# A change to a kernel

A Trainium2 kernel in raw Bass for eight cores. Each change is traced through the code before it is run; then its result is given, and at the end why.

## The inputs

From the reference program:

~~~python
kernel_name = 'mk_adj_preln_d4_adj_r2_3b94be'
~~~

The reference program's inputs, by name, type and shape, before any split over the cores:

~~~text
x: float32 [8, 1024, 128]
adj: int32 [1024, 1024]
L0_gnn_Ws: float32 [128, 64]
L0_gnn_Wt: float32 [128, 64]
L0_gnn_Wc: float32 [128, 128]
L1_gnn_Wq: float32 [128, 128]
L1_gnn_Wk: float32 [128, 128]
L1_gnn_Wv: float32 [128, 128]
L1_gnn_Wo: float32 [128, 128]
L1_gnn_bo: float32 [128]
L2_gnn_W: float32 [128, 128]
L2_gnn_a: float32 [256, 1]
L2_gnn_node_weights: float32 [1024]
L2_gnn_node_bias: float32 [1024]
L2_gnn_ln_gamma: float32 [128]
L2_gnn_ln_beta: float32 [128]
L3_gnn_W: float32 [128, 128]
L3_gnn_a: float32 [256, 1]
~~~

## The kernel

This version passes the check below. Parts that the changes do not touch are left out, as marked.

~~~python
from contextlib import ExitStack
import numpy as np
import concourse.bass as bass
from concourse import mybir
from concourse.alu_op_type import AluOpType as ALU
ACT = mybir.ActivationFunctionType
F32, F16, BF16, I32 = mybir.dt.float32, mybir.dt.float16, mybir.dt.bfloat16, mybir.dt.int32
CORES = 8
P = 128
N = 1024
D = 128
T = N // P
HT = T // 2
HALF = N // 2
HEADS = 4
DH = D // HEADS
# ... lines 17 to 19 left out
ALPHA = 0.2
SPLIT = 64.0
VSCALE = 256.0
SHIFT = 1024.0
PBIAS = float(8 * np.log(2.0))
WK = 3
S2_BANK = 3
ACC_BANK = 5
ACC1_BANK = 7
SPARE_BANK = 5
# ... lines 30 to 47 stand in the diff
        sched.extend(items)
    def s1(layer, u, t, *key_halves):
        return [("S1", layer, u, t, kh) for kh in key_halves]
    put(("LN", 0, 0), ("LN", 0, 1), ("NR", 0, 0), ("T", 0, 0), ("QK", 0, 0, 0), ("QK", 0, 1, 0))
    put(("NR", 0, 1), ("MASK", 0), ("SET1",), ("QL", 0, 0, 0), ("T", 0, 1), ("TURN", 0), ("QK", 0, 1, 1), ("MASK", 1))
    put(*s1(0, 0, 0, 0), ("MASK", 2), *s1(0, 0, 1, 0), ("TURN", 1), *s1(0, 0, 2, 0), ("TURN", 2), ("MASK", 3))
    put(*s1(0, 0, 3, 0), ("TURN", 3), *s1(0, 0, 0, 1), *s1(0, 0, 1, 1), *s1(0, 0, 2, 1), ("V", 0, 0), *s1(0, 0, 3, 1))
    put(("QK", 0, 0, 1), ("QL", 0, 1, 0), ("WARM", 2, 7), ("M", 0, 0), ("QL", 0, 1, 1), ("VL", 0, 0), ("WARM", 4, 7))
    put(("QL", 0, 0, 1))
    put(("MASK", HT))
    steps = 2 * T
    beside = {s: [] for s in range(steps + LAG)}
# ... lines 60 to 69 left out
    for s in range(steps + LAG):
        if s < steps:
            put(("S2", 0, s), ("EXP", 0, s))
        put(*beside[s])
        if 1 <= s <= steps:
            put(("LO", 0, s - 1))
        if s >= LAG:
            put(("AV", 0, s - LAG))
        if s - LAG in (T - 1, 2 * T - 1):
# ... lines 79 to 90 stand in the diff
    waiting += [("M", 1, 2 * HEADS - 1)]
    steps = HT * 2 * HEADS
    half = steps // 2
# ... lines 94 to 100 stand in the diff
            put(("S2", 1, s), ("EXP", 1, s))
        owed += S1_RATE
        rows = []
# ... lines 104 to 110 stand in the diff
        if 1 <= s <= steps:
            put(("LO", 1, s - 1))
        if s >= LAG:
            put(("AV", 1, s - LAG))
        put(*rows)
        if s >= LAG and (s - LAG) % HT == HT - 1:
            put(("OUT", 1, (s - LAG) // HT))
        put(*beside[s])
    put(("WARM", 6), ("G", 2, 0, 0, 0), ("G", 2, 0, 1, 0), ("OT", 1), ("WARM", 3))
    put(("G", 2, 0, 2, 0), ("G", 2, 0, 3, 0), ("WO", 1), ("N2", 0))
    for layer in (2, 3):
        g = [[[("G", layer, hf, t, kh) for t in range(HT)] for kh in range(2)] for hf in range(2)]
# ... lines 123 to 136 stand in the diff
        beside[HT + 2] += [("CB", layer, 1)]
        if layer == 2:
            beside[T + 4] += [("ELU", 0)]
            beside[T + 5] += [("LN", 3, 0)]
            beside[T + 6] += [("NR", 3, 0)]
# ... lines 142 to 148 stand in the diff
                put(("OUT", layer, (s - LAG) // T))
# ... lines 150 to 161 stand in the diff
    return WORK.index(item)
# ... lines 163 to 169 stand in the diff
MASKED = [item for item in SCHEDULE if item[0] == "ZM"]
def nth_masked(layer, s):
    same = [x for x in MASKED if (x[1:] in DVE_MASK) == ((layer, s) in DVE_MASK)]
    return same.index(("ZM", layer, s)) + 1
def acc_place(hf, n):
    if n < 3:
        return (ACC_BANK if hf == 0 else ACC_BANK + 2), n * VW
    return ACC_BANK + 1, hf * VW
def tiles_of(hf):
    return slice(hf * HT, (hf + 1) * HT)
def cols_of(hf):
    return slice(hf * HALF, (hf + 1) * HALF)
def tile_cols(t):
    return slice(t * P, (t + 1) * P)
def build(nc, x, adj, w, out):
    with ExitStack() as ctx:
        def sb(name, shape, dt=F32):
            return ctx.enter_context(nc.sbuf_tensor(name, shape, dt))
        def sem(name):
            return ctx.enter_context(nc.semaphore(name))
        x_sb = sb("x_sb", [P, T, D])
        adj_sb = sb("adj_sb", [P, T, N], I32)
        mask_a = sb("mask_a", [P, T, N], BF16)
        mask_t = sb("mask_t", [P, T, N], BF16)
        ident_f = sb("ident_f", [P, P])
        ident_b = sb("ident_b", [P, P], BF16)
        ident_h = sb("ident_h", [P, P], F16)
# ... lines 197 to 225 left out
        junk_g = sb("junk_g", [P, 2, HALF], BF16)
# ... lines 227 to 230 left out
        p_lo = sb("p_lo", [P, PLACES, 2 * HALF], F16)
        rec = sb("rec", [P, HT])
        raw = hn
        scaled = sb("scaled", [P, HT, D])
        offset = sb("offset", [P, 2, HT])
        v2 = sb("v2", [P, T, VW])
        v3 = sb("v3", [P, T, VW])
        ident_s1 = sb("ident_s1", [P, P])
# ... lines 239 to 246 stand in the diff
        z, zm, p_gat = later(0, 2), later(2, 2), later(4, 2)
        d_all = later(6)
        hp, neg = (later(7)[:, i].rearrange("p (t d) -> p t d", d=D) for i in range(2))
        bank = ctx.enter_context(nc.psum_tensor("bank", [P, 8, HALF], F32))
        x_in = [sem(f"x_in{hf}") for hf in range(2)]
        w_in = [sem(f"w_in{layer}") for layer in range(4)]
        w0_in = {name: sem(f"w0_in_{name}") for name in ("q0", "k0", "v0")}
        adj_in = [sem(f"adj_in{k}") for k in range(T)]
        out_done = sem("out_done")
        idents, blank, rows_set = sem("idents"), sem("blank"), sem("rows_set")
        consts = sem("consts")
        folded, shift_ready = sem("folded"), sem("shift_ready")
        stat_s, var_ready, eps_s, rstd_ready, ln_ready = (
            sem("stat_s"), sem("var_ready"), sem("eps_s"), sem("rstd_ready"), sem("ln_ready"))
        stat2_s, var2_ready, eps2_s, rstd2_ready, offset_ready, n2_ready, scaled_s, v2_ready = (
            sem("stat2_s"), sem("var2_ready"), sem("eps2_s"), sem("rstd2_ready"), sem("offset_ready"), sem("n2_ready"),
            sem("scaled_s"), sem("v2_ready"))
        wk_full = sem("wk_full")
        h_ready = sem("h_ready")
        hi_ready, qk_ready, v_hi, v_lo = sem("hi_ready"), sem("qk_ready"), sem("v_hi"), sem("v_lo")
        raw_ready, v3_ready = sem("raw_ready"), sem("v3_ready")
        st_in = [[[sem(f"st_{name}{h}_{hf}") for hf in range(2)] for h in range(HEADS)] for name in "qk"]
        masked, turned_out = sem("masked"), sem("turned_out")
        s1_done, m_row = sem("s1_done"), sem("m_row")
        s2_full, exp_done = sem("s2_full"), sem("exp_done")
        lo_dve, lo_pool, av_done = sem("lo_dve"), sem("lo_pool"), sem("av_done")
        rec_s, x_out = sem("rec_s"), sem("x_out")
        rec1_s, o_ready, ot_ready, bias_in, wo_out = (
            sem("rec1_s"), sem("o_ready"), sem("ot_ready"), sem("bias_in"), sem("wo_out"))
        gate_s = sem("gate_s")
# ... lines 277 to 283 stand in the diff
                eng.wait_ge(x_in[hf], 16)
            elif layer == 2:
                eng.wait_ge(wo_out, nth("WO", hf))
            else:
                eng.wait_ge(x_out, {1: 0, 3: 2}[layer] + hf + 1)
        def wait_released(eng, kind, *at):
            if kind == "T":
                eng.wait_ge(h_ready, nth(kind, *at))
            elif kind == "QK":
                eng.wait_ge(qk_ready, nth("QL", *at))
            elif kind == "V" and at[0] < 2:
                eng.wait_ge(v_lo, nth("VL", *at))
            elif kind == "V" and at[0] == 2:
                eng.wait_ge(raw_ready, at[1] + 1)
            elif kind == "V":
                eng.wait_ge(v3_ready, at[1] + 1)
            elif kind == "TURN":
                eng.wait_ge(turned_out, nth(kind, *at))
            elif kind == "S1":
                eng.wait_ge(s1_done, nth(kind, *at))
            elif kind == "M":
                eng.wait_ge(m_row, nth(kind, *at))
            elif kind == "OT":
                eng.wait_ge(ot_ready, nth(kind, *at))
            elif kind == "WO":
                eng.wait_ge(wo_out, nth(kind, *at))
            elif kind == "SA":
# ... lines 311 to 316 stand in the diff
                eng.wait_ge(folded, 2)
        def work_bank(*item):
            return bank[:, HELD_BANK[item] if item in HELD_BANK else ROTATED.index(item) % WK]
        def wait_low(eng, layer, s):
            if low_cols(layer, s, True):
                eng.wait_ge(lo_dve, nth_low(layer, s, True))
# ... lines 323 to 329 stand in the diff
            return steps[n][1:] if n >= 0 else None
        def place(layer, s, places):
            return ((2 * T if layer % 2 else 0) + s) % places
        def s2_bank(layer, s):
            return bank[:, S2_BANK + s % 2] if layer == 0 else \
                bank[:, S2_BANK + s % 2 * 2:S2_BANK + s % 2 * 2 + 2]
        block = ctx.enter_context(nc.Block())
        @block.sync
        def _(sp):
# ... lines 339 to 349 left out
            def stack(i, hf, h):
                sp.wait_ge(qk_ready, nth("QL", 1, i, hf))
                high, low, dst = high1[i], low1[i], (st_q, st_k)[i]
                rows = slice(h * DH, (h + 1) * DH)
# ... lines 354 to 375 left out
        def _(pe):
            def take(*item):
                if item not in HELD_BANK:
                    n = ROTATED.index(item)
                    if n >= WK:
                        wait_released(pe, *ROTATED[n - WK])
                return work_bank(*item)
            def transpose_rows(layer, hf):
                bk = take("T", layer, hf)
                for n in range(HT):
                    pe.wait_ge(ln_ready, HT * (nth("NR", layer, hf) - 1) + n + 1)
                    last = pe.transpose(bk[:, tile_cols(n)], hn[:, hf * HT + n], ident_f[:])
                last.then_inc(wk_full, 1)
            def project_qk(layer, i, hf):
# ... lines 390 to 396 left out
                pe.matmul(bk, weight[:], h_t[:, cols_of(hf)], start=True, stop=True).then_inc(wk_full, 1)
            def project_v(layer, hf):
# ... lines 399 to 408 left out
                last.then_inc(wk_full, 1)
            def turn_mask(k):
# ... lines 411 to 414 left out
                last.then_inc(wk_full, 1)
            def query_scores(layer, u, t, kh):
                bk = take("S1", layer, u, t, kh)
                if layer == 0:
                    pe.wait_ge(qk_ready, nth("QL", 0, 0, u))
                    pe.wait_ge(hi_ready, nth("QK", 0, 1, kh))
                    pe.matmul(bk, q_a[:, tile_cols(u * HT + t)], k_a[:, cols_of(kh)], start=True, stop=True)\
                        .then_inc(wk_full, 1)
                else:
                    hf, h = divmod(u, HEADS)
                    if u < 3:
                        pe.wait_ge(hi_ready, max(nth("QK", 1, 0, hf), nth("QK", 1, 1, kh)))
                        rows = slice(h * DH, (h + 1) * DH)
                        q, k = high1[0][rows], high1[1][rows]
                    else:
                        pe.wait_ge(st_in[0][h][hf], 3 * 16)
                        pe.wait_ge(st_in[1][h][kh], 3 * 16)
                        q, k = st_q[h][0:S1_ROW1], st_k[h][0:S1_ROW1]
                    pe.matmul(bk, q[:, tile_cols(hf * HT + t)], k[:, cols_of(kh)], start=True, stop=True)\
                        .then_inc(wk_full, 1)
            def maxima_row(layer, u):
                bk = take("M", layer, u)
                row = S1_ROW0 if layer == 0 else S1_ROW1
                pe.wait_ge(s1_done, max(nth("S1", layer, u, t, 1) for t in range(HT)))
# ... lines 439 to 441 left out
                last.then_inc(wk_full, 1)
            def key_scores(layer, s):
                dst = s2_bank(layer, s)
                if s >= 2:
                    pe.wait_ge(exp_done, nth("EXP", layer, s - 2))
                pe.wait_ge(rows_set, layer + 1)
                if layer == 0:
                    hf, kt = divmod(s, T)
                    pe.wait_ge(qk_ready, max(nth("QL", 0, 1, kh) for kh in range(2)))
                    pe.wait_ge(qk_ready, nth("QL", 0, 0, hf))
                    pe.wait_ge(m_row, nth("M", 0, hf))
# ... lines 453 to 457 left out
                else:
                    u, j = divmod(s, HT)
                    hf, h = divmod(u, HEADS)
                    pe.wait_ge(m_row, nth("M", 1, u))
                    if s == 0:
                        pe.wait_ge(qk_ready, nth("QL", 1, 1, 1))
                    if s == 1:
                        pe.wait_ge(v_lo, nth("VL", 1, 1))
# ... lines 466 to 473 left out
            def weigh_values0(s):
                hf, kt = divmod(s, T)
                pe.wait_ge(v_lo, nth("VL", 0, kt // HT))
                pe.wait_ge(exp_done, nth("EXP", 0, s))
                wait_low(pe, 0, s)
                at = place(0, s, PLACES)
                if s == 0:
                    pe.wait_ge(qk_ready, nth("QL", 0, 0, 1))
                for n in range(HT):
# ... lines 483 to 487 left out
                    pe.matmul(bank[:, bk, col:col + VW], hi, v0[:, kt, 0:VW], start=first, stop=False,
                              skip_group_check=True)
                    pe.matmul(bank[:, bk, col:col + D], hi, v0[:, kt, VW:], start=False, stop=False,
                              skip_group_check=True)
                    last = pe.matmul(bank[:, bk, col:col + VW], lo, v0[:, kt, 0:VW], start=False, stop=(kt == T - 1),
                                     skip_group_check=True)
                last.then_inc(av_done, 1)
            def weigh_values1(s):
                u, j = divmod(s, HT)
                h = u % HEADS
                pe.wait_ge(v_lo, nth("VL", 1, j // 2))
                pe.wait_ge(exp_done, nth("EXP", 1, s))
# ... lines 500 to 507 stand in the diff
                    for n in range(HT):
                        cols = slice(i * HALF + n * P, i * HALF + (n + 1) * P)
                        pe.matmul(bank[:, ACC1_BANK, n * width:(n + 1) * width], p_hi[:, at, cols], v1[:, h, kt],
                                  start=(kt == 0 and n == 0), stop=False, skip_group_check=True)
                        last = pe.matmul(bank[:, ACC1_BANK, n * width:n * width + DH + 1], p_lo[:, at, cols],
                                         v1[:, h, kt, 0:DH + 1], start=False, stop=(kt == T - 1),
                                         skip_group_check=True)
                last.then_inc(av_done, 1)
            def turn_heads(hf):
# ... lines 517 to 520 left out
                last.then_inc(wk_full, 1)
            def project_heads(hf):
                bk = take("WO", hf)
                pe.wait_ge(ot_ready, nth("OT", hf))
# ... lines 525 to 527 left out
                last.then_inc(wk_full, 1)
            def fold_weights():
# ... lines 530 to 536 left out
                pe.matmul(bk[:, D + 2:D + 4], w_sb["vt2"][:], w_s2[:, 0:2], start=False, stop=True,
                          skip_group_check=True).then_inc(wk_full, 1)
            def sum_vectors():
                bk = take("FOLD2")
                pe.wait_ge(folded, 1)
                pe.matmul(bk[:, 0:6], ones_f[:], w_s2[:], start=True, stop=True).then_inc(wk_full, 1)
            def score_columns(layer, hf):
                bk = take("SC", layer, hf)
                pe.wait_ge(folded, 1)
                pe.wait_ge(h_ready, nth("T", layer, hf))
                pair = w_s2[:, 4:6] if layer == 2 else w_s3[:]
                for n in range(HT):
                    last = pe.matmul(bk[:, 2 * n:2 * n + 2], h_t[:, tile_cols(hf * HT + n)], pair, start=(n == 0),
                                     stop=(n == HT - 1), skip_group_check=True)
                last.then_inc(wk_full, 1)
            def spread_s2(layer, hf):
                bk = take("SB", layer, hf)
# ... lines 554 to 560 stand in the diff
                    last = pe.matmul(bk[:, tile_cols(n)], s2_h[:, t:t + 1].to_broadcast([P, P]), ident_h[:],
                                     start=(n == 0), stop=(n == HT - 1), skip_group_check=True)
                last.then_inc(wk_full, 1)
            def spread_s1(layer, hf):
                bk = take("SA", layer, hf)
                pe.wait_ge(sv_ready, nth("SV", layer, hf))
                for n in range(HT):
# ... lines 568 to 573 stand in the diff
                if hf == 1:
                    pe.wait_ge(g_done, nth("G", layer, 1, HT - 1, 0))
                for n in range(HT):
                    last = pe.matmul(bank[:, S2_BANK + hf, tile_cols(n)], c_col[:, hf, n:n + 1].to_broadcast([P, P]),
                                     ident_h[:], start=(n == 0), stop=(n == HT - 1), skip_group_check=True)
                last.then_inc(cb_full, 1)
            def weigh_values(layer, s):
                hf, kt = divmod(s, T)
                if hf == 0:
                    pe.wait_ge(v2_ready if layer == 2 else v3_ready, kt // HT + 1)
                if s == T:
                    pe.wait_ge(g_done, nth("G", layer, 1, HT - 1, 1))
                pe.wait_ge(p_done, nth("EXP", layer, s) - nth("EXP", 2, 0) + 1)
                values = v2 if layer == 2 else v3
                for n in range(HT):
# ... lines 589 to 593 left out
                    bk, col = acc_place(hf, n)
                    first = kt == 0 and n in (0, 3) and not (hf == 1 and n == 3)
                    last = pe.matmul(bank[:, bk, col:col + VW], p_gat[:, s % 4, tile_cols(n)], values[:, kt],
                                     start=first, stop=(kt == T - 1), skip_group_check=True)
                last.then_inc(av_done, 1)
            pe.wait_ge(idents, 1)
            for _ in range(WARM_UP):
                pe.matmul(bank[:, ACC1_BANK, 0:P], ident_b[:], ident_b[:], start=True, stop=True)
# ... lines 602 to 607 stand in the diff
                elif kind == "QK":
                    project_qk(*at)
                elif kind == "V":
                    project_v(*at)
                elif kind == "TURN":
                    turn_mask(*at)
                elif kind == "S1":
                    query_scores(*at)
                elif kind == "M":
# ... lines 617 to 630 left out
                elif kind == "FOLD":
                    fold_weights()
                elif kind == "FOLD2":
                    sum_vectors()
                elif kind == "SB":
                    spread_s2(*at)
                elif kind == "SA":
                    spread_s1(*at)
                elif kind == "SC":
# ... lines 640 to 647 stand in the diff
                act.wait_ge(wk_full, use_no(*item) + 1)
                return work_bank(*item)
            def negative_rows(layer, hf):
                act.wait_ge(var_ready, nth("LN", layer, hf))
                for n in range(HT):
                    t = hf * HT + n
                    act.activation(hn[:, t], x_sb[:, t], ACT.Identity, bias=mean_var[:, hf, n, 0:1], scale=-1.0)\
                        .then_inc(ln_ready, 1)
            def rectify(layer, hf):
                bk = full("T", layer, hf)
                sign = -1.0 if (layer, hf) in ACT_ROWS else 1.0
                act.activation(h_t[:, cols_of(hf)], bk, ACT.Relu, scale=sign).then_inc(h_ready, 1)
            def high_qk(layer, i, hf):
                bk = full("QK", layer, i, hf)
                dst = (q_a, k_a)[i] if layer == 0 else high1[i]
                act.activation(dst[:, cols_of(hf)], bk, ACT.Copy, scale=SPLIT).then_inc(hi_ready, 1)
            def high_v(layer, hf):
# ... lines 665 to 671 left out
                elif layer == 3:
                    act.wait_ge(rstd_ready, nth("LN", 3, hf))
# ... lines 674 to 681 left out
            def probabilities(layer, s):
# ... lines 683 to 686 left out
                before = previous("EXP", layer, s, PLACES)
                if before is not None:
                    act.wait_ge(av_done, nth("AV", *before))
                flat = src if layer == 0 else src.rearrange("p a b -> p (a b)")
                act.activation(p32[:, at, 0:width], flat, ACT.Exp, scale=scale).then_inc(exp_done, 1)
            def place_maxima(layer, u):
                bk = full("M", layer, u)
                if layer == 0:
                    dst, row = q_b, slice(S1_ROW0, S1_ROW0 + 1)
                    cols = cols_of(u)
                else:
                    dst, row = st_q[u % HEADS], slice(S1_ROW1, S1_ROW1 + 1)
                    cols = cols_of(u // HEADS)
                unit = SPLIT ** 2 * (1.0 if layer == 0 else float(np.sqrt(DH)))
                act.activation(dst[row, cols], bk[row], ACT.Copy, scale=-1.0, bias=PBIAS * unit / SHIFT).then_inc(m_row, 1)
            def gat_probabilities(layer, s):
                hf, kt = divmod(s, T)
                wait_masked(act, layer, s)
                if layer == 3 or s >= 4:
                    act.wait_ge(av_done, nth("AV", *previous("AV", layer, s, 4)))
                act.activation(p_gat[:, s % 4], zm[:, s % 4], ACT.Exp, bias=s_col[:, kt, 1:2]).then_inc(p_done, 1)
# ... lines 708 to 717 left out
            def row_scores(layer, hf):
                bk = full("SA", layer, hf)
                if layer == 3:
                    act.wait_ge(z_done, nth("Z", 2, hf * T + T - 1))
                act.activation(d_all[:, hf], bk, ACT.Copy).then_inc(d_ready, 1)
            def columns(layer, hf):
                act.wait_ge(sv_ready, nth("SV", layer, hf))
                tiles = tiles_of(hf)
                s2 = s_col[:, tiles, 1:2]
                act.activation(s2_fall[:, tiles].unsqueeze(2), s2, ACT.Copy, scale=ALPHA - 1.0).then_inc(sc_ready, 1)
# ... lines 728 to 761 left out
        def _(dve):
            def full(*item):
                dve.wait_ge(wk_full, use_no(*item) + 1)
                return work_bank(*item)
            def norm_stats(layer, hf):
# ... lines 767 to 770 left out
                dve.wait_ge(stat_s, nth("LN", layer, hf))
# ... lines 772 to 774 left out
            def norm_rows(layer, hf):
                if (layer, hf) in ACT_ROWS:
                    return
                if layer < 2:
                    dve.wait_ge(rstd_ready, nth("LN", layer, hf))
                else:
                    dve.wait_ge(var_ready, nth("LN", layer, hf))
                for n in range(HT):
# ... lines 783 to 786 left out
                    else:
                        dve.tensor_scalar(hn[:, t], x_sb[:, t], mean, None, ALU.subtract).then_inc(ln_ready, 1)
# ... lines 789 to 797 left out
            def fold_inputs():
# ... lines 799 to 802 left out
                dve.tensor_scalar(w_sb["v1"][:], w_sb["v1"][:], VSCALE, None, ALU.mult).then_inc(consts, 1)
# ... lines 804 to 809 left out
            def vector_sums():
                dve.tensor_copy(w_s2_sums[:], full("FOLD2")[:, 0:6]).then_inc(folded, 1)
                dve.wait_ge(folded, 2)
                dve.tensor_tensor(s_shift[:], w_sb["shift2"][:].unsqueeze(2).to_broadcast([P, T, 2]),
                                  w_s2_sums[:, 4:6].unsqueeze(1).to_broadcast([P, T, 2]), ALU.mult).then_inc(folded, 1)
            def read_columns(layer, hf):
                cols = full("SC", layer, hf)[:, 0:2 * HT].rearrange("p (t s) -> p t s", s=2)
                tiles = tiles_of(hf)
                if layer == 3:
                    dve.wait_ge(rstd_ready, nth("LN", 3, hf))
# ... lines 820 to 827 left out
                dve.tensor_tensor(s_col[:, tiles], s_part[:], s_shift[:, tiles], ALU.add).then_inc(sc_read, 1)
            def score_values(layer, hf):
# ... lines 830 to 834 left out
                if layer == 2:
                    dve.wait_ge(sc_read, nth("SC", layer, hf))
# ... lines 837 to 840 left out
                    dve.tensor_tensor(s, s, s_part[:], ALU.subtract).then_inc(sv_s, 1)
                    dve.wait_ge(sv_s, 5 * hf + 3)
                    dve.wait_ge(rstd2_ready, hf + 1)
                    dve.tensor_tensor(s, s, each_token(rstd[:, hf]), ALU.mult).then_inc(sv_s, 1)
                    dve.wait_ge(sv_s, 5 * hf + 4)
                    dve.tensor_tensor(s, s, each_score(w_s2_sums[:, 2:4]), ALU.add).then_inc(sv_s, 1)
                    dve.wait_ge(sv_s, 5 * hf + 5)
                else:
                    dve.wait_ge(sc_read, nth("SC", layer, hf))
                dve.tensor_copy(s2_h[:, tiles_of(hf)].unsqueeze(2), s[:, :, 1:2]).then_inc(sv_ready, 1)
# ... lines 851 to 853 left out
            def low_qk(layer, i, hf):
                bk = full("QK", layer, i, hf)
                cols = cols_of(hf)
                dve.wait_ge(hi_ready, nth("QK", layer, i, hf))
                if layer == 1:
                    rest(low1[i][:, cols], bk, SPLIT, high1[i][:, cols]).then_inc(qk_ready, 1)
                elif i == 0:
                    dve.tensor_copy(q_b[0:DK, cols], q_a[0:DK, cols])
                    rest(q_a[DK:P, cols], bk[DK:P], SPLIT, q_a[DK:P, cols]).then_inc(qk_ready, 1)
                else:
                    rest(k_b[0:DK, cols], bk[0:DK], SPLIT, k_a[0:DK, cols]).then_inc(qk_ready, 1)
            def low_v(layer, hf):
                bk = full("V", layer, hf)
                tiles = tiles_of(hf)
                dve.wait_ge(v_hi, nth("V", layer, hf))
# ... lines 869 to 871 left out
                else:
                    dve.tensor_tensor(v1[:, :, tiles, DH + 1:AW - 1].rearrange("p h t d -> p t h d"),
                                      bk.rearrange("p (t h d) -> p t h d", t=HT, h=HEADS),
                                      v1[:, :, tiles, 0:DH].rearrange("p h t d -> p t h d"),
                                      ALU.subtract).then_inc(v_lo, 1)
# ... lines 877 to 886 left out
            def make_mask(k):
                dve.wait_ge(adj_in[k], 16)
                dve.tensor_scalar(mask_a[:, k], adj_sb[:, k], 0.0, -BIG, ALU.is_le, ALU.mult).then_inc(masked, 1)
            def row_maxima(layer, u, t, kh):
# ... lines 891 to 894 left out
                if kh == 0:
                    least, dst = -3.0e38, mx_half[:, layer, u, t:t + 1]
                else:
                    dve.wait_ge(s1_done, nth("S1", layer, u, t, 0))
                    least, dst = mx_half[:, layer, u, t:t + 1], mx[:, layer, u, t:t + 1]
                dve.tensor_tensor_reduce(junk[:, nth("S1", layer, u, t, kh) % WK], bk, mask_a[:, hf * HT + t, cols_of(kh)],
                                         1.0 / SHIFT, least, ALU.add, ALU.max, dst).then_inc(s1_done, 1)
            def low_parts(layer, s):
                dve.wait_ge(exp_done, nth("EXP", layer, s))
# ... lines 904 to 906 left out
            def divide_rows(layer, hf, dst, add):
# ... lines 908 to 910 left out
                bk, _ = acc_place(hf, 0)
                dens = bank[:, bk, 0:3 * VW].rearrange("p (t c) -> p t c", t=3)[:, :, D:VW]
                dve.reciprocal(rec[:, 0:3].unsqueeze(2), dens).then_inc(rec_s, 1)
# ... lines 914 to 919 left out
            def add_rows(layer, hf):
                rows = lambda n: x_sb[:, hf * HT + n]
                divide_rows(layer, hf, rows, rows).then_inc(x_out, 1)
            def head_rows(u):
# ... lines 924 to 930 left out
                dve.tensor_tensor(o_sum[:], sums[:, :, 0, 0:DH], o_sum[:], ALU.add).then_inc(rec1_s, 1)
                if h == 0 and hf == 1:
                    dve.wait_ge(ot_ready, nth("OT", 0))
# ... lines 934 to 936 left out
            def add_heads(hf):
# ... lines 938 to 940 left out
                dve.tensor_tensor(xs, xs, bk.rearrange("p (t d) -> p t d", t=HT), ALU.add).then_inc(wo_out, 1)
            def gat_out(hf):
                divide_rows(2, hf, lambda n: hp[:, n], lambda n: v2[:, hf * HT + n, 0:D]).then_inc(hp_s, 1)
                dve.wait_ge(hp_s, hf + 1)
                xs = x_sb[:, tiles_of(hf)]
                dve.scalar_tensor_tensor(out=xs, in0=hp[:], scalar=0.0, in1=xs, op0=ALU.max, op1=ALU.add)\
                    .then_inc(pos_s, 1)
            def elu(hf):
                xs = x_sb[:, tiles_of(hf)]
                dve.wait_ge(elu_ready, hf + 1)
# ... lines 951 to 976 stand in the diff
                dve.wait_ge(d_ready, nth("SA", layer, hf))
# ... lines 978 to 991 stand in the diff
                if kind == "LN":
                    norm_stats(*at)
                elif kind == "CONST1":
                    fold_inputs()
                elif kind == "FOLD":
                    fold_weights()
                elif kind == "FOLD2":
                    vector_sums()
                elif kind == "SC":
# ... lines 1001 to 1023 left out
                        gat_out(at[1])
                elif kind == "ELU":
                    elu(*at)
                elif kind == "WO":
                    add_heads(*at)
                elif kind == "LN2":
                    value_stats(*at)
                elif kind == "G":
# ... lines 1032 to 1037 stand in the diff
                    masked_exponents(*at)
        @block.gpsimd
        def _(pool):
            def constants():
                for ident in (ident_f, ident_b, ident_h):
                    pool.memset(ident[:], 0.0).then_inc(blank, 1)
                pool.memset(minus_half[:], -0.5).then_inc(blank, 1)
                for k, ident in enumerate((ident_f, ident_b, ident_h)):
# ... lines 1046 to 1054 left out
            def constants1():
                pool.wait_ge(rows_set, 1)
                pool.wait_ge(ln_ready, HT * nth("NR", 0, 1))
# ... lines 1058 to 1070 left out
            def inverse_root(layer, hf):
                pool.wait_ge(var_ready, nth("LN", layer, hf))
                pool.tensor_scalar(var_eps[:, hf], mean_var[:, hf, :, 1], EPS, None, ALU.add).then_inc(eps_s, 1)
                pool.wait_ge(eps_s, nth("LN", layer, hf))
                pool.tensor_tensor(rstd[:, hf], var_eps[:, hf], minus_half[:], ALU.pow).then_inc(rstd_ready, 1)
                if layer == 2:
                    pool.wait_ge(folded, 1)
                    pool.wait_ge(rstd_ready, nth("LN", 2, hf))
                    pool.tensor_tensor(gate[:, tiles_of(hf)], gate1[:, tiles_of(hf)], rstd[:, hf], ALU.mult).then_inc(gate_s, 1)
            def value_root(hf):
                pool.wait_ge(var2_ready, hf + 1)
                pool.tensor_scalar(var_eps[:, hf], mean_var[:, hf, :, 1], EPS, None, ALU.add).then_inc(eps2_s, 1)
                pool.wait_ge(eps2_s, 2 * hf + 1)
                pool.tensor_tensor(rstd[:, hf], var_eps[:, hf], minus_half[:], ALU.pow).then_inc(rstd2_ready, 1)
                pool.tensor_scalar(offset[:, hf], mean_var[:, hf, :, 0], -1.0, None, ALU.mult).then_inc(eps2_s, 1)
                pool.wait_ge(eps2_s, 2 * hf + 2)
                pool.wait_ge(rstd2_ready, hf + 1)
                pool.tensor_tensor(offset[:, hf], offset[:, hf], rstd[:, hf], ALU.mult).then_inc(offset_ready, 1)
            def low_parts(layer, s):
                pool.wait_ge(exp_done, nth("EXP", layer, s))
# ... lines 1091 to 1093 left out
            def node_shifts():
                pool.wait_ge(folded, 1)
                pool.wait_ge(ln_ready, HT * nth("NR", 1, 1))
# ... lines 1097 to 1100 left out
            def add_bias(hf):
                pool.wait_ge(w_in[1], 16 * 5)
                pool.wait_ge(ln_ready, HT * nth("NR", 1, 1))
# ... lines 1104 to 1106 left out
            def scale_values(hf):
# ... lines 1108 to 1110 left out
                    pool.wait_ge(v2_ready, 1)
                pool.tensor_tensor(scaled[:], raw[:, tiles_of(hf)], w_sb["gamma2"][:].unsqueeze(1).to_broadcast([P, HT, D]),
                                   ALU.mult).then_inc(scaled_s, 1)
                pool.wait_ge(scaled_s, hf + 1)
                pool.tensor_tensor(v2[:, tiles_of(hf), 0:D], scaled[:],
                                   w_sb["beta2"][:].unsqueeze(1).to_broadcast([P, HT, D]), ALU.add).then_inc(v2_ready, 1)
            def masked_exponents(layer, s):
# ... lines 1118 to 1129 stand in the diff
                elif kind == "LO" and low_cols(*at, False):
                    low_parts(*at)
                elif kind == "BIAS":
# ... lines 1133 to 1139 stand in the diff
                elif kind == "ZM" and tuple(at) not in DVE_MASK:
                    masked_exponents(*at)
def kernel(x, adj, L0_gnn_Ws, L0_gnn_Wt, L0_gnn_Wc, L1_gnn_Wq, L1_gnn_Wk, L1_gnn_Wv, L1_gnn_Wo, L1_gnn_bo, L2_gnn_W,
           L2_gnn_a, L2_gnn_node_weights, L2_gnn_node_bias, L2_gnn_ln_gamma, L2_gnn_ln_beta, L3_gnn_W, L3_gnn_a):
    import concourse.bacc as bacc
    from concourse.bass_utils import run_bass_kernel_spmd
    def rows(v):
        return np.broadcast_to(np.asarray(v)[None, :], (P, len(v)))
# ... lines 1148 to 1172 left out
~~~

## The check

Each version is built for the chip and then run in the instruction-level simulator with its race detector on. The run must end, and the outputs must be finite and agree with the reference within bounds. A version can fail by a data race, a semaphore race, a deadlock, NaN or inf, wrong values, a read of memory that it has not written, or a refusal by the build. The simulator fills memory that was never written with NaN and refuses most reads of bytes that still belong to an earlier tile. The race detector takes semaphore waits and drains, with what follows from them, as order. Queue order serves between TensorE's matmuls and transposes, except in the row-tile case below; on another engine it does not order a compute instruction's write after an earlier compute instruction's read, whatever the distance. It also counts as data races, when nothing orders them, two engines on one PSUM bank and 32-partition quadrant, reads included; two matmuls from different row tiles of one tiling mode into one bank and quadrant; and two Pool instructions in which different Q7 cores both read or both write the same 16 partitions, the cores being counted from each operand's start partition. A wait on an engine's compute instruction covers its earlier compute instructions. Most reads of SBUF or PSUM bytes last written under another tensor's name are refused, padding included.

## Change 1, to the kernel above

~~~diff
--- before.py
+++ after.py
@@ -30,18 +30,19 @@
 VW = D + 1
 LAG = 3
 S1_RATE = 2.5
-S1_LEAD = 2.0
+S1_LEAD = -2.5
 WARM_UP = 56
 PLACES = 6
 DVE_LOW0 = (0, 2, 3, 5, 6)
-ALL_DVE1 = 24
+DVE_LOW1 = (21, 22, 24, 25, 26, 28, 29, 30, 31)
 AW = 2 * (DH + 1)
 ACT_ROWS = ((2, 0),)
-DVE_MASK = ((2, 7), (3, 7), (3, 10), (3, 13), (3, 15))
+DVE_MASK = ((3, 10), (3, 13), (3, 15))
 S1_ROW0, S1_ROW1 = DK, 3 * DH
 L1_BEFORE = ((3, ("LN", 1, 0)), (6, ("NR", 1, 0)))
-L2_BEFORE = ((4, ("OT", 0)), (5, ("WO", 0)), (6, ("LN", 2, 0)), (8, ("NR", 2, 0)), (9, ("T", 2, 0)),
-             (10, ("V", 2, 0), ("SC", 2, 0)), (11, ("LN2", 0)), (15, ("SV", 2, 0)), (16, ("SB", 2, 0)))
+L2_BEFORE = ((4, ("OT", 0)), (5, ("WO", 0)), (6, ("LN", 2, 0)), (8, ("ROOT", 2, 0), ("NR", 2, 0)),
+             (9, ("T", 2, 0)), (10, ("V", 2, 0), ("SC", 2, 0)), (11, ("LN2", 0)), (12, ("ROOT2", 0)),
+             (16, ("SV", 2, 0)), (17, ("SB", 2, 0)))
 def make_schedule():
     sched = []
     def put(*items):
@@ -79,12 +80,13 @@
             put(("OUT", 0, (s - LAG) // T))
         if s == steps - 1:
             put(("T", 1, 0))
-    put(("QK", 1, 1, 0), ("QK", 1, 0, 0), ("LN", 1, 1), ("QL", 1, 1, 0), ("QL", 1, 0, 0), ("V", 1, 0), ("WARM", 6, 4))
-    put(("NR", 1, 1), ("T", 1, 1), ("BIAS", 0), *s1(1, 0, 0, 0), ("QK", 1, 1, 1), *s1(1, 0, 1, 0), *s1(1, 0, 2, 0))
-    put(*s1(1, 0, 3, 0), ("V", 1, 1), *s1(1, 0, 0, 1), *s1(1, 0, 1, 1), ("QK", 1, 0, 1), *s1(1, 0, 2, 1), *s1(1, 0, 3, 1))
-    put(("WARM", 5, 3), ("M", 1, 0), ("WARM", 3, 3), ("QL", 1, 1, 1), ("VL", 1, 0), ("VL", 1, 1))
+    put(("QK", 1, 1, 0), ("QK", 1, 0, 0), ("LN", 1, 1), ("QL", 1, 1, 0), ("QL", 1, 0, 0), ("V", 1, 0), ("WARM", 9, 4))
+    put(("NR", 1, 1), ("T", 1, 1), ("BIAS", 0), *s1(1, 0, 0, 0), ("WARM", 2, 4), ("QK", 1, 1, 1), *s1(1, 0, 1, 0))
+    put(*s1(1, 0, 2, 0), *s1(1, 0, 3, 0), ("V", 1, 1), *s1(1, 0, 0, 1), *s1(1, 0, 1, 1), ("WARM", 3, 3), *s1(1, 0, 2, 1))
+    put(*s1(1, 0, 3, 1), ("WARM", 5, 3), ("M", 1, 0), ("QL", 1, 1, 1), ("VL", 1, 0), ("VL", 1, 1))
+    put(*s1(1, 1, 0, 0), *s1(1, 1, 1, 0), *s1(1, 1, 2, 0))
     put(("SHIFT",), ("BIAS", 1))
-    waiting = [x for kh in range(2) for t in range(HT) for x in s1(1, 1, t, kh)]
+    waiting = [x for kh in range(2) for t in range(HT) for x in s1(1, 1, t, kh)][3:]
     for u in range(2, 2 * HEADS):
         scores = [x for kh in range(2) for t in range(HT) for x in s1(1, u, t, kh)]
         waiting += scores[0:1] + [("M", 1, u - 1)] + scores[1:]
@@ -94,7 +96,7 @@
     beside = {s: [] for s in range(steps + LAG)}
     for later, *items in L2_BEFORE:
         beside[half + later] += items
-    beside[0] += [("QL", 1, 0, 1)]
+    beside[5] += [("QK", 1, 0, 1), ("QL", 1, 0, 1)]
     owed = S1_LEAD
     for s in range(steps + LAG):
         if s < steps:
@@ -104,7 +106,7 @@
         while waiting and (owed >= 1 or waiting[0][0] == "M"):
             item = waiting.pop(0)
             if item[0] == "M":
-                rows.append(item)
+                rows += [("FILL", 16), item] if item == ("M", 1, 1) else [item]
             else:
                 put(item)
             owed -= 1 if item[0] == "S1" else 0
@@ -123,14 +125,14 @@
         if layer == 2:
             put(("LN", 2, 1), ("WARM", 12), ("NR", 2, 1), ("T", 2, 1), ("WARM", 3), *g[1][0][0:2], ("V", 2, 1))
             put(("SC", 2, 1), ("SA", 2, 0), ("V2", 0), ("LN2", 1), *g[1][0][2:], ("WARM", 12), ("SV", 2, 1), ("SB", 2, 1))
-            put(("WARM", 8), ("N2", 1), *g[0][1], ("V2", 1), ("C", 2, 0), ("CB", 2, 0))
+            put(("WARM", 13), ("N2", 1), *g[0][1], ("V2", 1), ("C", 2, 0), ("CM", 2, 0), ("CB", 2, 0))
         else:
-            put(("SC", 3, 0), ("SV", 3, 0), ("SB", 3, 0), ("ELU", 1), ("LN", 3, 1), ("V", 3, 0), ("WARM", 8))
+            put(("SC", 3, 0), ("WARM", 6), ("SV", 3, 0), ("SB", 3, 0), ("ELU", 1), ("LN", 3, 1), ("V", 3, 0), ("WARM", 5))
             put(("NR", 3, 1), ("T", 3, 1), ("WARM", 2), *g[0][0], ("SC", 3, 1), ("SV", 3, 1), g[1][0][0])
-            put(("SB", 3, 1), *g[0][1], ("V", 3, 1), ("SA", 3, 0), ("C", 3, 0), ("CB", 3, 0), *g[1][0][1:3])
+            put(("SB", 3, 1), *g[0][1], ("V", 3, 1), ("SA", 3, 0), ("WARM", 5), ("C", 3, 0), ("CM", 3, 0), ("CB", 3, 0))
         steps = 2 * T
         beside = {s: [] for s in range(steps + LAG)}
-        beside[0] += [("SA", layer, 1)] + ([("G", 3, 1, 3, 0)] if layer == 3 else [])
+        beside[0] += [("CM", layer, 1), ("SA", layer, 1)] + (g[1][0][1:] if layer == 3 else [])
         for t in range(HT):
             beside[1 + t] += [("G", layer, 1, t, 1)]
         beside[HT + 1] += [("C", layer, 1)]
@@ -142,7 +144,7 @@
             beside[T + 7] += [("T", 3, 0)]
         for s in range(steps + LAG):
             if s < steps:
-                put(("Z", layer, s), ("ZM", layer, s), ("EXP", layer, s))
+                put(*([("ZF", layer, s)] if s < 2 else [("Z", layer, s), ("ZM", layer, s)]), ("EXP", layer, s))
             if s >= LAG:
                 put(("AV", layer, s - LAG))
             if s - LAG in (T - 1, 2 * T - 1):
@@ -150,12 +152,12 @@
             put(*beside[s])
     return sched
 SCHEDULE = make_schedule()
-ON_WORK_BANKS = ("FOLD", "T", "QK", "V", "TURN", "S1", "M", "OT", "WO", "SB", "SA", "SC", "FOLD2")
+ON_WORK_BANKS = ("FOLD", "T", "QK", "V", "TURN", "S1", "M", "OT", "WO", "SB", "SA", "SC", "FOLD2", "CM")
 WORK = [item for item in SCHEDULE if item[0] in ON_WORK_BANKS]
 def nth(*item):
     return [x for x in SCHEDULE if x[0] == item[0]].index(item) + 1
 HELD_BANK = {("QK", 0, 1, 0): 3, ("QK", 0, 1, 1): 4, ("T", 1, 0): 5, ("T", 1, 1): 3, ("QK", 1, 1, 1): 4, ("V", 1, 0): 6,
-             ("V", 1, 1): 5, ("QK", 1, 0, 1): 7, ("V", 0, 0): 5, ("QK", 0, 0, 1): 6,
+             ("V", 1, 1): 5, ("V", 0, 0): 5, ("QK", 0, 0, 1): 6,
              ("SB", 2, 0): 4, ("SB", 2, 1): 7, ("SB", 3, 0): 4, ("SB", 3, 1): 7}
 ROTATED = [item for item in WORK if item not in HELD_BANK]
 def use_no(*item):
@@ -163,7 +165,7 @@
 def low_cols(layer, s, vector):
     if layer == 0:
         return slice(0, HALF) if (s % 8 in DVE_LOW0 or s == 2 * T - 1) == vector else None
-    return slice(0, 2 * HALF) if (s >= ALL_DVE1) == vector else None
+    return slice(0, 2 * HALF) if (s in DVE_LOW1) == vector else None
 LOWS = [item for item in SCHEDULE if item[0] == "LO"]
 def nth_low(layer, s, vector):
     return sum(low_cols(*x[1:], vector) is not None for x in LOWS[:LOWS.index(("LO", layer, s)) + 1])
@@ -239,8 +241,7 @@
         s2_h = sb("s2_h", [P, T], F16)
         s_col, s_part = sb("s_col", [P, T, 2]), sb("s_part", [P, HT, 2])
         s2_fall = sb("s2_fall", [P, T])
-        g_max = sb("g_max", [P, T, 2])
-        g_both, fall = sb("g_both", [P, 2, HT]), sb("fall", [P, 2, HT])
+        g_half, fall = sb("g_half", [P, T]), sb("fall", [P, 2, HT])
         c_col = sb("c_col", [P, 2, HT], F16)
         def later(k, blocks=1):
             return adj_sb[:, k:k + blocks].bitcast(F32).rearrange("p a (b c) -> p (a b) c", c=HALF)
@@ -277,7 +278,7 @@
         sc_read, sv_s, sv_ready = sem("sc_read"), sem("sv_s"), sem("sv_ready")
         sc_ready = sem("sc_ready")
         g_done, c_s, c_ready, cb_full, d_ready = sem("g_done"), sem("c_s"), sem("c_ready"), sem("cb_full"), sem("d_ready")
-        z_done, zm_dve, zm_pool, p_done = sem("z_done"), sem("zm_dve"), sem("zm_pool"), sem("p_done")
+        z_done, zf_done, zm_dve, zm_pool, p_done = sem("z_done"), sem("zf_done"), sem("zm_dve"), sem("zm_pool"), sem("p_done")
         hp_s, pos_s, neg_s, elu_ready = sem("hp_s"), sem("pos_s"), sem("neg_s"), sem("elu_ready")
         def wait_rows(eng, layer, hf):
             if layer == 0:
@@ -311,6 +312,8 @@
                 eng.wait_ge(d_ready, nth("SA", *at))
             elif kind == "SC":
                 eng.wait_ge(sc_read, nth(kind, *at))
+            elif kind == "CM":
+                eng.wait_ge(zf_done, nth("ZF", *at))
             elif kind == "FOLD":
                 eng.wait_ge(folded, 1)
             elif kind == "FOLD2":
@@ -323,7 +326,10 @@
             if low_cols(layer, s, False):
                 eng.wait_ge(lo_pool, nth_low(layer, s, False))
         def wait_masked(eng, layer, s):
-            eng.wait_ge(zm_dve if (layer, s) in DVE_MASK else zm_pool, nth_masked(layer, s))
+            if s < 2:
+                eng.wait_ge(zf_done, nth("ZF", layer, s))
+            else:
+                eng.wait_ge(zm_dve if (layer, s) in DVE_MASK else zm_pool, nth_masked(layer, s))
         def previous(kind, layer, s, places):
             steps = [item for item in SCHEDULE if item[0] == kind and (item[1] < 2) == (layer < 2)]
             n = steps.index((kind, layer, s)) - places
@@ -500,8 +506,6 @@
                 wait_low(pe, 1, s)
                 if j == 0 and u > 0:
                     pe.wait_ge(o_ready, u)
-                if s == 0:
-                    pe.wait_ge(qk_ready, nth("QL", 1, 0, 1))
                 at, width = place(1, s, PLACES), AW
                 for i in range(2):
                     kt = 2 * j + i
@@ -554,7 +558,7 @@
                 if hf == 0 and layer == 2:
                     pe.wait_ge(exp_done, nth("EXP", 1, HT * 2 * HEADS - 2))
                 if hf == 0 and layer == 3:
-                    pe.wait_ge(z_done, 2 * T)
+                    pe.wait_ge(z_done, nth("Z", 2, 2 * T - 1))
                 pe.wait_ge(sv_ready, nth("SV", layer, hf))
                 for n in range(HT):
                     t = hf * HT + n
@@ -568,6 +572,14 @@
                     t = hf * HT + n
                     last = pe.matmul(bk[:, tile_cols(n)], s_col[:, t, 0:1].to_broadcast([P, P]), ident_s1[:],
                                      start=(n == 0), stop=(n == HT - 1), skip_group_check=True)
+                last.then_inc(wk_full, 1)
+            def masked_shifts(layer, s):
+                bk = take("CM", layer, s)
+                pe.matmul(bk, ident_b[:], mask_t[:, s, cols_of(0)], start=True, stop=False, skip_group_check=True)
+                pe.wait_ge(c_ready, nth("C", layer, 0))
+                for n in range(HT):
+                    last = pe.matmul(bk[:, tile_cols(n)], c_col[:, 0, n:n + 1].to_broadcast([P, P]), ident_h[:],
+                                     start=False, stop=(n == HT - 1), skip_group_check=True)
                 last.then_inc(wk_full, 1)
             def spread_c(layer, hf):
                 pe.wait_ge(c_ready, nth("C", layer, hf))
@@ -602,6 +614,10 @@
             def keep_warm(products, at=SPARE_BANK):
                 for _ in range(products):
                     pe.matmul(bank[:, at], ident_b[:], mask_a[:, 0, 0:HALF], start=True, stop=True)
+            def keep_busy(products):
+                for _ in range(products):
+                    pe.matmul(bank[:, ACC1_BANK, HALF - P:], ident_b[:], mask_a[:, 0, 0:P], start=False, stop=False,
+                              skip_group_check=True)
             for kind, *at in SCHEDULE:
                 if kind == "T":
                     transpose_rows(*at)
@@ -640,8 +656,12 @@
                     score_columns(*at)
                 elif kind == "CB":
                     spread_c(*at)
+                elif kind == "CM":
+                    masked_shifts(*at)
                 elif kind == "WARM":
                     keep_warm(*at)
+                elif kind == "FILL":
+                    keep_busy(*at)
         @block.scalar
         def _(act):
             def full(*item):
@@ -951,26 +971,29 @@
                 dve.wait_ge(pos_s, hf + 1)
                 dve.scalar_tensor_tensor(out=xs, in0=neg[:], scalar=-1.0, in1=xs, op0=ALU.add, op1=ALU.add)\
                     .then_inc(x_out, 1)
+            def g_max(hf):
+                return bank[:, S2_BANK + 1 if hf else ACC_BANK + 1, 0:HT]
             def neighbour_maxima(layer, hf, t, kh):
                 n = nth("G", layer, hf, t, kh)
                 bk = full("SB", layer, kh)
                 if n > 2:
                     dve.wait_ge(g_done, n - 2)
-                dve.tensor_tensor_reduce(junk_g[:, n % 2], bk, mask_a[:, hf * HT + t, cols_of(kh)],
-                                         1.0, -3.0e38, ALU.add, ALU.max, g_max[:, hf * HT + t, kh:kh + 1])\
-                    .then_inc(g_done, 1)
+                half = g_half[:, hf * HT + t:hf * HT + t + 1]
+                if kh == 0:
+                    least, dst = -3.0e38, half
+                else:
+                    dve.wait_ge(g_done, nth("G", layer, hf, HT - 1 if hf else t, 0))
+                    least, dst = half, g_max(hf)[:, t:t + 1]
+                dve.tensor_tensor_reduce(junk_g[:, n % 2], bk, mask_a[:, hf * HT + t, cols_of(kh)], 1.0, least,
+                                         ALU.add, ALU.max, dst).then_inc(g_done, 1)
             def shifts(layer, hf):
                 last_g = nth("G", layer, hf, HT - 1, 1)
-                done = 2 * (nth("C", layer, hf) - 1)
                 dve.wait_ge(g_done, last_g)
-                s1 = s_col[:, tiles_of(hf), 0:1]
-                both = g_max[:, tiles_of(hf)]
-                dve.tensor_tensor(g_both[:, hf].unsqueeze(2), both[:, :, 0:1], both[:, :, 1:2], ALU.max).then_inc(c_s, 1)
-                dve.wait_ge(c_s, done + 1)
-                dve.scalar_tensor_tensor(out=fall[:, hf].unsqueeze(2), in0=s1, scalar=ALPHA - 1.0,
-                                         in1=g_both[:, hf].unsqueeze(2), op0=ALU.mult, op1=ALU.subtract).then_inc(c_s, 1)
-                dve.wait_ge(c_s, done + 2)
-                dve.scalar_tensor_tensor(out=c_col[:, hf], in0=g_both[:, hf], scalar=-ALPHA, in1=fall[:, hf], op0=ALU.mult,
+                s1, most = s_col[:, tiles_of(hf), 0:1], g_max(hf)
+                dve.scalar_tensor_tensor(out=fall[:, hf].unsqueeze(2), in0=s1, scalar=ALPHA - 1.0, in1=most.unsqueeze(2),
+                                         op0=ALU.mult, op1=ALU.subtract).then_inc(c_s, 1)
+                dve.wait_ge(c_s, nth("C", layer, hf))
+                dve.scalar_tensor_tensor(out=c_col[:, hf], in0=most, scalar=-ALPHA, in1=fall[:, hf], op0=ALU.mult,
                                          op1=ALU.min).then_inc(c_ready, 1)
             def exponents(layer, s):
                 hf, kt = divmod(s, T)
@@ -978,14 +1001,22 @@
                 dve.wait_ge(cb_full, nth("CB", layer, hf))
                 dve.wait_ge(sc_ready, nth("SV", layer, 1))
                 if layer == 3 or s >= 4:
-                    wait_masked(dve, *previous("ZM", layer, s, 4))
+                    wait_masked(dve, *previous("EXP", layer, s, 4))
                 dve.scalar_tensor_tensor(out=z[:, s % 4], in0=d_all[:, hf], scalar=s2_fall[:, kt:kt + 1],
                                          in1=bank[:, S2_BANK + hf], op0=ALU.max, op1=ALU.add).then_inc(z_done, 1)
+            def first_exponents(layer, s):
+                dve.wait_ge(d_ready, nth("SA", layer, 0))
+                dve.wait_ge(sc_ready, nth("SV", layer, 0))
+                if layer == 3:
+                    before = previous("EXP", layer, s, 4)
+                    dve.wait_ge(p_done, nth("EXP", *before) - nth("EXP", 2, 0) + 1)
+                dve.scalar_tensor_tensor(out=zm[:, s % 4], in0=d_all[:, 0], scalar=s2_fall[:, s:s + 1],
+                                         in1=full("CM", layer, s), op0=ALU.max, op1=ALU.add).then_inc(zf_done, 1)
             def masked_exponents(layer, s):
                 hf, kt = divmod(s, T)
                 dve.wait_ge(z_done, nth("Z", layer, s))
                 if layer == 3 or s >= 4:
-                    before = previous("ZM", layer, s, 4)
+                    before = previous("EXP", layer, s, 4)
                     dve.wait_ge(p_done, nth("EXP", *before) - nth("EXP", 2, 0) + 1)
                 dve.tensor_tensor(zm[:, s % 4], z[:, s % 4], mask_t[:, kt, cols_of(hf)], ALU.add).then_inc(zm_dve, 1)
             for kind, *at in SCHEDULE:
@@ -1032,6 +1063,8 @@
                     neighbour_maxima(*at)
                 elif kind == "C":
                     shifts(*at)
+                elif kind == "ZF":
+                    first_exponents(*at)
                 elif kind == "Z":
                     exponents(*at)
                 elif kind == "ZM" and tuple(at) in DVE_MASK:
@@ -1118,12 +1151,12 @@
                 hf, kt = divmod(s, T)
                 pool.wait_ge(z_done, nth("Z", layer, s))
                 if layer == 3 or s >= 4:
-                    before = previous("ZM", layer, s, 4)
+                    before = previous("EXP", layer, s, 4)
                     pool.wait_ge(p_done, nth("EXP", *before) - nth("EXP", 2, 0) + 1)
                 pool.tensor_tensor(zm[:, s % 4], z[:, s % 4], mask_t[:, kt, cols_of(hf)], ALU.add).then_inc(zm_pool, 1)
             constants()
             for kind, *at in SCHEDULE:
-                if kind == "LN":
+                if kind == "ROOT" or kind == "LN" and ("ROOT", *at) not in SCHEDULE:
                     inverse_root(*at)
                 elif kind == "SET1":
                     constants1()
@@ -1133,7 +1166,7 @@
                     add_bias(*at)
                 elif kind == "SHIFT":
                     node_shifts()
-                elif kind == "LN2":
+                elif kind == "ROOT2" or kind == "LN2" and ("ROOT2", *at) not in SCHEDULE:
                     value_root(*at)
                 elif kind == "V2":
                     scale_values(*at)
~~~

### Trace

1. Hunks in order:
 - Constants: `S1_LEAD` becomes -2.5, `DVE_LOW1` replaces `ALL_DVE1`, and `DVE_MASK` shrinks. `L2_BEFORE` gains `ROOT`/`ROOT2` and moves `SV`, `SB`.
 - Layer 1 schedule: WARM products on banks 3 and 4 change. Three `S1(1,1,..)` items move ahead. `QK(1,0,1)` moves to `beside[5]` on a rotated bank, and `FILL` comes before `M(1,1)`.
 - Layers 2 and 3 schedule: new `CM` and `ZF`, different WARM counts, G items moved.
 - `g_max` leaves SBUF for PSUM banks 6 and 4, with the partial in `g_half`. `shifts` is one operation shorter.
 - New semaphore `zf_done`, and waits in `wait_released`, `wait_masked` and `previous("EXP")`.
 - `weigh_values1` loses its `QL(1,0,1)` wait. The 2*T wait becomes `nth("Z",2,2*T-1)`.
 - New PE code: `masked_shifts` and `keep_busy`. Pool dispatch changes for `ROOT` and `ROOT2`.

2. FILL: where does it land? `waiting` starts with 8-3=5 items of u=1. `owed` is 0 at s=0. At s=1 it is 2.5 (two items), at s=2 it is 3.0 (three items). At s=3 it is 2.5: `S1(1,2,0,0)`, then `M(1,1)` goes to `rows`. PE therefore runs AV(1,0), 16 fills, M(1,1), and then S2(1,4), which needs M(1,1).

3. Fills write bank 7, columns 384..511, `start=False`. AV(1,0) came first with `start=(kt == 0 and n == 0)`, which clears the whole bank's bits, so the first fill overwrites stale data. The accumulators take 4*66=264 columns, so columns are disjoint. Could DVE be reading bank 7 then? OUT(1,0) is put at s=6 and needs AV(1,3), which follows the fills on PE. The same in-order completion covers the fills.

4. The removed wait in `weigh_values1` guarded bank 7 while `QK(1,0,1)` lived there. The item is no longer in `HELD_BANK`. Remaining older reader: OUT(0,1) on DVE. PE passed T(1,1), which waits `ln_ready`, hence LN(1,1), hence `x_out` of OUT(0,1). Closed.

5. `QK(1,0,1)` rotated at s=5: `take` waits for the item three back, and `wait_released` for it uses `nth("QL",1,0,1)`, put right after. First user is S1(1,4,0,0), the 22nd item. Cumulative owed is 22.5 at s=9, so it comes later. QL order (1,1,0),(1,0,0),(1,1,1),(1,0,1) is unchanged, so counts hold. The order of SP's `stack` calls is left out. A deadlock would need SP to stack the second query half ahead of something wanted before s=5; this cannot be read off.

6. WARM on bank 3 (3 products) after S1(1,0,1,1): T(1,1) sat there, read by ACT. S1(1,0,0,1) waits `hi_ready` for QK(1,1,1), later on ACT than `rectify(1,1)`. WARM on bank 4 precedes QK(1,1,1), and AV(0,15) already waited EXP(0,15). New bank-5 WARMs in layer 3 follow SC(3,0), whose `h_ready` wait puts `gat_out(0)` behind. No overlap remains.

7. DVE_LOW1: both counts come from `low_cols`, and `wait_low` uses the same predicate. The `p_lo` slot's previous reader is AV(s-6), which EXP(s) waits for before either engine writes.

8. ROOT(2,0): Pool now reads `mean_var[:,0]` at step 24, and LN2(0) rewrites `mean_var` at step 27. ACT's `negative_rows` waits only `var_ready`, so is Pool's read ordered before DVE's write? Before, pool LOs after LN might have carried order. Pool now has LO 23 before ROOT and 27 after. `value_stats` is left out. For hf=1, however, no pool LO follows LN(2,1) in either version, so the order there must come from elsewhere, most plausibly a hidden wait written for both halves (`gate_s` or `rstd_ready`). That inference leaves some risk. `eps_s` counts still match, since ROOT(2,0) precedes LN(2,1). ROOT2(0) at 28 precedes SV(2,0) at 32. SB at 16+17=33 fits the 35 slots.

9. `g_max(0)` is bank 6, columns 0..3. Layer 2: G(2,0,t,1) waits SB(2,1), behind AV(1,31) on PE, which waited EXP(1,31), the last reader of banks 5 and 6. Layer 3: `gat_out(1)` has finished on DVE with `hp_s` waited. The next PE write is AV(layer,0), which waits `p_done`, through ZF and CM to `c_ready`, incremented by the last reader of `most`.

10. `g_max(1)` is bank 4, where SB(layer,0) sits. The kh=1 branch waits `nth("G", layer, hf, HT - 1 if hf else t, 0)`: for hf=1 every kh=0 read of bank 4 has ended. In layer 3 `g[1][0][1:]` is in `beside[0]`, ahead of `beside[1+t]`. CB(layer,1) overwrites bank 4 after `c_ready` of C(layer,1). During G(layer,1,·,1), PE writes banks 3, 5, 6 and rotated 0..2, none of them 4. `g_half` is read after the same wait.

11. Operands: each new DVE instruction has one PSUM tensor input (`bk`, `most`, CM's bank). This meets the Trainium skill's PSUM limit of one tensor input from PSUM for VectorE. Outputs to PSUM are fp32, four bytes.

12. CM: PE accumulates `mask_t[:, s, 0:512]` with `start=True`, then `c_col` with `start=False` after `c_ready`: c plus mask in fp32. ZF adds max(d, s2_fall), the same value as Z then ZM. Rotation: SC(2,1), SA(2,0), CM(2,0), CM(2,1), SA(2,1), T(3,0). T(3,0) waits `zf_done` for CM(2,0), already issued on DVE. CM(layer,1) is at the end of step 0, ahead of ZF(layer,1). No cycle.

13. Slots: ZF(3,0) waits `previous("EXP",3,0,4)`=(2,12), so `zm[0]` has been read. Z(3,4) waits only `zf_done` of ZF(3,0), while `z[0]` was last read by Pool in ZM(2,12). Is that ordered? ZF(3,0) waited `p_done` of EXP(2,12), and ACT waited `zm_pool` for it. Closed by transitivity. A middle trip, Z(2,9), has previous (2,5), an ordinary mask wait.

14. `z_done` counts 14 per layer: `nth("Z",2,7)`=6 and `nth("Z",2,15)`=14, so no wait asks for an unreachable 16 from layer 2. SA(3,0) overwriting `d_all[:,0]` also needs the ZF reads finished, and they precede Z(2,7) on DVE. `c_s` grows once per C, matching `nth("C", ...)`.

15. Nothing printed shows a fault. The riskiest access is the PSUM maximum in bank 4 beside SB(layer,0), closed by the `HT - 1 if hf else t` wait and by `c_ready` before CB. Residual doubt lies in the unseen `value_stats` and SP order. The forecast is that this version should pass.

Verdict before the run: it passes the check (chance of passing: 80 in 100).

### Result

The version passed the check. It also gave the right result on a Trainium2 chip.

## Why change 1 passed

A near version failed with a data race:

~~~text
RaceCondition: Single-core race (core 0)
WRITE(bank) without proper synchronization with prior op READ(bank) which is DVE instruction #485, but this WRITE is only synchronized with DVE instructions through #484.
Prior Instruction I-3705 : DVE TENSOR_TENSOR_REDUCE_ADD_MAX wait:S[g_done]>=26 out=[dt.bfloat16@junk_g_set:[[1024, 128], [1, 512]], dt.float32@g_half_set+7:[[8, 128], [1, 1]]] in=[dt.float32@bank_set+2048:[[4096, 128], [1, 512]], dt.bfloat16@mask_a_set+7168:[[8192, 128], [1, 512]], -300000000000000000000000000000000000000, 1] isa_opcode=174 verify=True op_name=TENSOR_TENSOR_REDUCE_ADD_MAX rd1_en=True subdim=0 shape=CustomDveShape.TTSS imm2=0.0 row=1 perf_max=0 stateful=False 
[cut]
~~~

From that version to this one:

~~~diff
--- before.py
+++ after.py
@@ -983,5 +983,5 @@
                     least, dst = -3.0e38, half
                 else:
-                    dve.wait_ge(g_done, nth("G", layer, hf, t, 0))
+                    dve.wait_ge(g_done, nth("G", layer, hf, HT - 1 if hf else t, 0))
                     least, dst = half, g_max(hf)[:, t:t + 1]
                 dve.tensor_tensor_reduce(junk_g[:, n % 2], bk, mask_a[:, hf * HT + t, cols_of(kh)], 1.0, least,
~~~

The easiest place to break is the new maximum in PSUM. For `hf` = 1, `g_max(hf)` is columns 0 to 3 of bank 4 (`S2_BANK + 1`), and `HELD_BANK` puts SB(3,0), the `kh` = 0 operand, in that bank too.

In layer 3 the G order is four, one (`g[1][0][0]`), four, then `g[1][0][1:]`. G(3,1,0,0) is therefore number 21 and G(3,1,3,0) number 28, and G(3,1,0,1) follows as 29.

With the near version's `nth("G", layer, hf, t, 0)`, number 29 waited for 21 and, by `n - 2`, for 27. Number 28 stayed uncovered. The message fits: its reader waits for 26, takes `bank_set+2048` (4 × 512, bank 4) with mask tile 7, and the write is ordered only through #484, one short of #485. The writer is cut off, but only G(3,1,0,1) fits: number 30 already waits for 28 by `n - 2`, and CB(3,1) waits for `c_ready`.

`HT - 1 if hf else t` makes it wait for 28. Layer 2 was safe either way: its `kh` = 0 items are numbers 1 to 8, and number 13 already waits for 11. The deciding rule is the check's: a DVE write after an earlier DVE read of the same bytes needs a wait or an explicit drain. PE's overwrite by CB(3,1) comes after `c_ready`.

The trace in hindsight. The forecast was right. Step 10 decided it: it named bank 4, SB(layer,0), the `kh` = 0 reads and the exact wait, and step 15 ranked that access riskiest. It did not count that in layer 3 `n - 2` gives only 27 of the 28 needed, which is why that line is indispensable there. 

The recounted numbers agree: S1(1,4,0,0) is the 22nd item with 22.5 owed at s=9, 4 × 66 = 264 columns, and 14 `z_done` counts per layer.

Step 5 (order of `stack`) and step 8 (hidden waits) rested on left-out lines; the passing run settles both doubts for the checker.

To carry over. When a result moves into a PSUM bank that still holds another operand, number the same-engine instructions in schedule order per layer. Check that the first write's wait covers the last read of the overwritten columns, not merely the read for its own tile.
